# A change to a kernel

A Trainium2 kernel in raw Bass. Each change is traced through the code before it is run; then its result is given, and at the end why.

## The inputs

From the reference program:

~~~python
kernel_name = 'mk_seq_postln_d2_jaxref_r8_4fcd9f'
~~~

The reference program's inputs, by name, type and shape:

~~~text
L0_attn_x: float32 [4, 512, 128]
L0_attn_W_qkv: float32 [384, 128]
L0_attn_W_out: float32 [128, 128]
L0_ffn_shared_w1: float32 [512, 128]
L0_ffn_shared_w2: float32 [128, 512]
L0_ffn_experts_w1: float32 [8, 512, 128]
L0_ffn_experts_w2: float32 [8, 128, 512]
L0_ffn_gate_w: float32 [8, 128]
L1_attn_norm_w: float32 [128]
L1_attn_W_in: float32 [128, 512]
L1_attn_conv_w: float32 [256, 1, 4]
L1_attn_W_x: float32 [256, 96]
L1_attn_W_dt: float32 [64, 256]
L1_attn_b_dt: float32 [256]
L1_attn_A_log: float32 [256, 16]
L1_attn_D_param: float32 [256]
L1_attn_W_out: float32 [256, 128]
L1_ffn_w_router: float32 [128, 8]
L1_ffn_w_gate: float32 [8, 128, 512]
L1_ffn_w_up: float32 [8, 128, 512]
L1_ffn_w_down: float32 [8, 512, 128]
L1_ffn_ws_gate: float32 [128, 512]
L1_ffn_ws_up: float32 [128, 512]
L1_ffn_ws_down: float32 [512, 128]
~~~

## The kernel

This version passes the check below. Parts that the changes do not touch are left out, as marked.

~~~python
import numpy as np
import concourse.bass as bass
from concourse import mybir
from contextlib import ExitStack, contextmanager
F32 = mybir.dt.float32
BF16 = mybir.dt.bfloat16
I32 = mybir.dt.int32
U32 = mybir.dt.uint32
ALU = mybir.AluOpType
ACT = mybir.ActivationFunctionType
AXX = mybir.AxisListType.X
ds = bass.ds
P = 128
D = 128
NB = 4
S = 512
QT = S // P
T = NB * S
NT = T // P
NE = 8
HID = 512
HB = HID // P
ROUTED = (2 * T + NE * (P - 1)) // P
PAIRS = 2 * NT
RING = 8
BACK = 4 * T
EI = 256
EH = EI // P
NS = 16
KC = 4
DTR = 64
BC = 2 * NS
LN_EPS = 1e-5
RMS_EPS = 1e-6
SCALE = float(D) ** -0.5
NEVER = -3.0e38
class Steps:
    def __init__(self, eng, sem):
        self.eng, self.sem, self.n, self.marks = eng, sem, 0, 0
    def mark(self, ins):
        ins.then_inc(self.sem, 1)
        self.n = self.n + 1
        self.marks += 1
    def link(self, ins):
        self.mark(ins)
        self.eng.wait_ge(self.sem, self.n)
    @contextmanager
    def loop(self, lo, hi, per):
        base, before = self.n, self.marks
        with self.eng.Fori(0, hi - lo) as i:
            self.n = base + i * per
            yield i + lo
            assert self.marks - before == per, (self.marks - before, per)
        self.n = base + (hi - lo) * per
class Share:
    def __init__(self, sem, base):
        self.sem, self.base = sem, base
    def at(self, n):
        return self.sem, n + self.base
def build(nc, a, out):
    ctx = ExitStack()
    with ctx:
        def sb(name, shape, dt=F32):
            return ctx.enter_context(nc.sbuf_tensor(name, shape, dt))
        def sem(name):
            return ctx.enter_context(nc.semaphore(name))
        xn_rows = nc.dram_tensor("xn_rows", (T, D), F32).ap()
        y_choice = nc.dram_tensor("y_choice", (2 * T, D), F32).ap()
        bc_rows = nc.dram_tensor("bc_rows", (NB * NS, 2 * S), F32).ap()
# ... lines 70 to 72 left out
        before = sb("before", [P, P])
# ... lines 74 to 102 left out
        shift = sb("shift", [P, QT])
        half = sb("half", [P, 2, NT])
        eps = sb("eps", [P, 2, NT])
        logits = sb("logits", [P, NT, NE])
        rank8 = sb("rank8", [P, NE]); rank8i = sb("rank8i", [P, NE], I32)
        slot_row = sb("slot_row", [P, ROUTED]); slot_rowi = sb("slot_rowi", [P, ROUTED], I32)
        eq = sb("eq", [P, NT, NE]); sc = sb("sc", [P, NT, NE]); l2 = sb("l2", [P, NT, NE])
        oh = [sb(f"oh{k}", [P, NT, NE]) for k in range(2)]
        mm = [sb(f"mm{k}", [P, NT]) for k in range(2)]
        ms = [sb(f"ms{k}", [P, NT]) for k in range(2)]
        mask = sb("mask", [P, NE, NT])
        gap = sb("gap", [P, NT]); egap = sb("egap", [P, NT]); den = sb("den", [P, NT]); zsum = sb("zsum", [P, NT])
        gates = [sb(f"gates{k}", [P, NT]) for k in range(2)]
        carry = sb("carry", [P, NE, NT])
        incl = sb("incl", [P, NE, NT])
        cnt_i = sb("cnt_i", [P, NE], I32); cnt = sb("cnt", [P, NE]); ends = sb("ends", [P, NE]); offs = sb("offs", [P, NE])
        pos = sb("pos", [P, NT, NE]); posk = sb("posk", [P, NT, NE]); posf = sb("posf", [P, 2, NT])
        posi = sb("posi", [P, PAIRS], I32); lane_i = sb("lane_i", [P, PAIRS], I32); slot_i = sb("slot_i", [P, PAIRS], I32)
        lane = sb("lane", [P, PAIRS], BF16); slot_of = sb("slot_of", [P, PAIRS], BF16)
        counti = sb("counti", [P, P], I32); count_up = sb("count_up", [P, P], BF16)
        group_i = sb("group_i", [P, PAIRS], I32); group_no = sb("group_no", [P, PAIRS], BF16)
        row_i = sb("row_i", [P, 1], I32); row_no = sb("row_no", [P, 1])
        slot_ef = sb("slot_ef", [P, ROUTED])
        held = sb("held", [P, ROUTED]); vacant = sb("vacant", [P, ROUTED])
        held_i = sb("held_i", [P, ROUTED], U32); source = sb("source", [P, ROUTED], U32)
        dest = sb("dest", [P, ROUTED], U32)
        slot_e = sb("slot_e", [P, ROUTED], I32)
        xin = [rows[:, (QT + k) * D:(QT + k + 1) * D] for k in range(4)] + [normed[:, k, :] for k in range(4)]
        xT = [sb(f"xT{k}", [P, P]) for k in range(2)]
        wide = sb("wide", [P, 8 * HID])
        th, ga, hs, hT = ([wide[:, (2 * j + k) * HID:(2 * j + k + 1) * HID] for k in range(2)] for j in range(4))
        yout = [sb(f"yout{k}", [P, D]) for k in range(4)] + [pre[:, k, :] for k in range(4)]
        work = sb("work", [P, 12 * 1024])
        def area(at, *shape):
            n = int(np.prod(shape))
            v = work[:, at:at + n]
            if len(shape) == 2:
                v = v.rearrange("p (a b) -> p a b", a=shape[0])
            return v
        past = area(11792, ROUTED, NE)
        xb = area(0, QT, D)
        xbT = area(512, S)
# ... lines 145 to 148 left out
        mx = area(6656, QT); nmx = area(6660, QT); rs = area(6664, QT); rinv = area(6668, QT)
        lane_oh = area(2048, 2048).bitcast(BF16).rearrange("p (g r) -> p g r", g=PAIRS)
        slot_oh = area(4096, PAIRS * ROUTED // 2).bitcast(BF16).rearrange("p (g s) -> p g s", g=PAIRS)
        marks = area(4736, PAIRS * ROUTED).bitcast(BF16).rearrange("p (g c s) -> p g c s", g=PAIRS, c=2)
        sT = [area(6720 + 2048 * k, HB, S) for k in range(2)]
        base = [wide[:, 0:T], area(0, T)]
# ... lines 155 to 169 left out
        def halves_in(w, at):
            return w[:, at:at + EH * S].rearrange("p (h t) -> p h t", h=EH)
# ... lines 172 to 176 left out
        ps = ctx.enter_context(nc.psum_tensor("ps", [P, 8, 512], F32))
        def bank(k, n=512):
            return ps[:, k, 0:n]
        dbu = ps[:, 1:3, :]
        du = ps[:, 4:6, :]
        LOOSE = (0, 3)
        def tile_of(ap, t):
            return ap[:, ds(t * D, D)]
        def x_tile(t):
            return x_all[:, ds(t * D, D)]
        def x_seq(b):
            return x_all[:, ds(b * QT * D, QT * D)].rearrange("p (q w) -> p q w", w=D)
        def tiles(ap):
            return ap.rearrange("p (q d) -> p q d", d=D)
        def layers(name, per_layer):
            s = sem(name)
            return [Share(s, l * per_layer) for l in range(2)]
        def fetches(k):
            return (ROUTED - k + RING - 1) // RING
        ld_x = sem("ld_x"); ld_gate = sem("ld_gate"); ld_att = sem("ld_att"); ld_f0 = sem("ld_f0"); ld_f1 = sem("ld_f1"); ld_ss = sem("ld_ss")
        consts = sem("consts"); diag_set = sem("diag_set")
        w_ps = sem("w_ps"); w_set = sem("w_set")
        pool_step = sem("pool_step"); dve_step = sem("dve_step"); act_step = sem("act_step")
        xb_loaded = sem("xb_loaded"); xbT_ps = sem("xbT_ps"); xbT_set = sem("xbT_set")
        qm_ps = sem("qm_ps"); qmT_set = sem("qmT_set"); v_ps = sem("v_ps"); v_set = sem("v_set")
        scores_ps = sem("scores_ps"); nmax_set = sem("nmax_set"); probs_set = sem("probs_set")
        pT_ps = sem("pT_ps"); pT_set = sem("pT_set"); ctx_ps = sem("ctx_ps"); ctx_added = sem("ctx_added")
        stats_set = layers("stats_set", NB); rstd_set = layers("rstd_set", NB)
        normed_set = layers("normed_set", NB); kept = layers("kept", NB)
        xs_stored = layers("xs_stored", 16 * NB)
        nT_ps = layers("nT_ps", NB); nT_set = layers("nT_set", NB)
        logit_ps = layers("logit_ps", NB); logits_set = layers("logits_set", NB)
        mask_set = layers("mask_set", 1); count_ps = layers("count_ps", 1)
        counts_taken = layers("counts_taken", 1)
        gap_set = layers("gap_set", 1); egap_set = layers("egap_set", 1)
        onehot_set = layers("onehot_set", 1); table_ps = layers("table_ps", 1)
        expert_set = layers("expert_set", 1); idx_set = layers("idx_set", 1)
        sh_ps = layers("sh_ps", NB * HB); gate_set = layers("gate_set", 0); sT_set = layers("sT_set", NB * HB)
        sy_ps = layers("sy_ps", NB); base_set = layers("base_set", NB)
        xin_loaded_ = [layers(f"xin_loaded{k}", 16 * fetches(k)) for k in range(RING)]
        xin_loaded = [[r[l] for r in xin_loaded_] for l in range(2)]
        x_ps = layers("x_ps", ROUTED); xT_set = layers("xT_set", ROUTED)
        h_ps = layers("h_ps", ROUTED); th_set = layers("th_set", 0)
        hs_set = layers("hs_set", ROUTED); hT_ps = layers("hT_ps", ROUTED)
        hT_set = layers("hT_set", ROUTED); y_ps = layers("y_ps", ROUTED)
        yout_set = layers("yout_set", ROUTED)
        ys_sent_ = [layers(f"ys_sent{k}", 16 * fetches(k)) for k in range(RING)]
        ys_sent = [[r[l] for r in ys_sent_] for l in range(2)]
        gathered_ = [layers(f"gathered{k}", NB // 2 * 32) for k in range(2)]
        gathered = [[r[l] for r in gathered_] for l in range(2)]
        fix_mid = sem("fix_mid")
        var_set = layers("var_set", 2)
        std_set = layers("std_set", 2); layer_out = layers("layer_out", NB)
        out_stored = sem("out_stored")
        taps_ps = sem("taps_ps"); taps_set = sem("taps_set"); bias_set = sem("bias_set"); pull_set = sem("pull_set"); rms_set = sem("rms_set")
# ... lines 232 to 244 left out
        def slot_steps(step):
            for i in range(-2, ROUTED + 1):
                step(i)
        before_ps, tiles_ps = (ps[:, 0, P + k * NT * NE:P + (k + 1) * NT * NE] for k in range(2))
        GROUPS = (((0, 1), (1, NB)), tuple((b, b + 1) for b in range(NB)))
        def valid(i, n=ROUTED):
            return 0 <= i < n
        def wait_pos(eng, s, value):
            if value <= 0:
                return
            eng.wait_ge(*s.at(value))
        @block.sync
        def _(sp):
            def load_seq(b):
                if not isinstance(b, int):
                    sp.wait_ge(xbT_ps, b)
                sp.dma_start(xb, a["x"][ds(b * S, S), :].rearrange("(q p) d -> p q d", p=P)).then_inc(xb_loaded, 16)
            def load_weights(done, *pairs):
                for dst, name in pairs:
                    sp.dma_start(dst[:], a[name]).then_inc(done, 16)
# ... lines 265 to 275 left out
            def keep_rows(l, b):
                sp.wait_ge(*normed_set[l].at(b + 1))
                sp.dma_start(xn_rows[ds(b * S, S), :].rearrange("(q p) d -> p q d", p=P),
                             x_seq(b) if l else normed[:, :, :]).then_inc(xs_stored[l].sem, 16)
# ... lines 280 to 295 left out
            def spread_rows(b):
# ... lines 297 to 301 left out
                for j in range(NS):
# ... lines 303 to 305 left out
                    if n >= 4:
                        sp.wait_ge(hc_set, n - 3)
                    sp.dma_start(bc_all[j % 4], bc_rows[n:n + 1, :].to_broadcast([P, 2 * S])).then_inc(bc_loaded[j % 4], 16)
            for b in range(NB):
                spread_rows(b)
# ... lines 311 to 317 left out
        def _(pe):
# ... lines 319 to 325 left out
            def project(b):
                pe.wait_ge(xb_loaded, b * 16 + 16)
                for q in range(QT):
                    last = tr(ps[:, 6, q * P:(q + 1) * P], xb[:, q, :], ident[:, :])
                last.then_inc(xbT_ps, 1)
                pe.wait_ge(xbT_set, b + 1)
                mm_(bank(5), wqk[:, :], xbT, start=True, stop=True).then_inc(qm_ps, 1)
                for q in range(QT):
                    last = mm_(ps[:, 6, q * P:(q + 1) * P], xbT[:, q * P:(q + 1) * P], wvo[:, :], start=True, stop=True)
                last.then_inc(v_ps, 1)
            def turn_rows(l, b):
                pe.wait_ge(*normed_set[l].at(b + 1))
                for q in range(QT):
                    last = tr(ps[:, 5, q * P:(q + 1) * P], normed[:, q, :], ident[:, :])
                last.then_inc(nT_ps[l].sem, 1)
            def score_rows(l, b):
                pe.wait_ge(*nT_set[l].at(b + 1))
                for q in range(QT):
                    last = mm_(ps[:, 6, q * NE:(q + 1) * NE], nT_all[:, b * S + q * P:b * S + (q + 1) * P], gate[l][:, :],
                               start=True, stop=True)
                last.then_inc(logit_ps[l].sem, 1)
                pe.wait_ge(*logits_set[l].at(b + 1))
            def router(l, b):
                turn_rows(l, b)
                score_rows(l, b)
# ... lines 351 to 365 left out
            def shared_down(l, b):
                pe.wait_ge(*sT_set[l].at((b + 1) * HB))
                if b >= 2:
                    pe.wait_ge(*base_set[l].at(b - 1))
                for q in range(QT):
                    for j in range(HB):
                        last = mm_(ps[:, 2 + b % 2, q * P:(q + 1) * P], sT[b % 2][:, j, q * P:(q + 1) * P],
                                   (wd if l else w2)[:, NE * HID + j * D:NE * HID + (j + 1) * D], start=(j == 0), stop=(j == HB - 1))
                last.then_inc(sy_ps[l].sem, 1)
# ... lines 375 to 381 left out
                def turn(q):
                    pe.wait_ge(probs_set, b * QT + (q + 1))
                    if q > 0 or not first:
                        pe.wait_ge(pT_set, b * QT + q)
                    for k in range(QT):
                        last = tr(ps[:, 7, k * P:(k + 1) * P], probs[:, q, k * P:(k + 1) * P], ident[:, :])
                    last.then_inc(pT_ps, 1)
                def context(q):
                    pe.wait_ge(pT_set, b * QT + (q + 1))
                    if q == 0 and not first:
                        pe.wait_ge(ctx_added, b)
                    for k in range(QT):
                        last = mm_(ps[:, 4, q * P:(q + 1) * P], pT[q % 2][:, k * P:(k + 1) * P],
                                   tile_of(v_all, b * QT + k), start=(k == 0), stop=(k == QT - 1))
                    last.then_inc(ctx_ps, 1)
# ... lines 397 to 408 left out
            attend(NB - 1, False, True)
            pe.wait_ge(ld_f0, 32)
            shared_up(0, 0, (0, 1, 2))
            turn_rows(0, NB - 1)
            shared_up(0, 0, (3,))
            score_rows(0, NB - 1)
            def moe(l):
                wa, wb, wc = ((w1, None, w2), (wg, wu, wd))[l]
                hbank = (4, 6)
                pe.wait_ge(*((ld_f0, 32), (ld_f1, 48))[l])
                def counts():
                    pe.wait_ge(*mask_set[l].at(1))
                    if l == 0:
                        pe.wait_ge(*sT_set[0].at(HB))
                    flat = mask[:, :, :].rearrange("p e t -> p (e t)")
                    mm_(before_ps, before[:, :], flat, start=True, stop=True)
                    mm_(tiles_ps, ones[:, :], flat, start=True, stop=True).then_inc(count_ps[l].sem, 1)
                def table():
                    pe.wait_ge(*onehot_set[l].at(1))
                    for g in range(PAIRS):
                        last = mm_(ps[:, 1, 0:2 * ROUTED], lane_oh[:, g, :], marks[:, g, :, :].rearrange("p c s -> p (c s)"),
                                   start=(g == 0), stop=(g == PAIRS - 1))
                    last.then_inc(table_ps[l].sem, 1)
                if l == 0:
                    shared_up(l, 1, (0, 1, 2))
                else:
                    shared_up(l, 0, (3,))
                counts()
                shared_up(l, 1, (3,) if l == 0 else range(HB))
                shared_down(l, 0)
                if l == 0:
                    shared_up(l, 2)
                    shared_down(l, 1)
                    table()
                    shared_up(l, 3)
                else:
                    shared_up(l, 2, (0, 1))
                    table()
                    shared_down(l, 1)
# ... lines 448 to 455 left out
                def expert_of(i):
                    if i not in expert:
                        expert[i] = pe.value_load(slot_e[0:1, i:i + 1], min_val=0, max_val=NE * HID)
                    return expert[i]
                def step(i):
# ... lines 461 to 466 left out
                    if valid(h):
# ... lines 468 to 471 left out
                        last = mm_(bank(hbank[0] + p), xT[p][:, :], wa[:, ds(e, HID)], start=True, stop=True)
                        if wb is not None:
                            last = mm_(bank(hbank[1] + p), xT[p][:, :], wb[:, ds(e, HID)], start=True, stop=True)
                        last.then_inc(h_ps[l].sem, 1)
# ... lines 476 to 494 left out
            pe.wait_ge(diag_set, 2 + EH)
            pe.wait_ge(*yout_set[0].at(ROUTED))
            for k in range(2):
                mm_(bank(6 + k), ones[:, :], tap_diag[:, k * 512:(k + 1) * 512], start=True, stop=True)
            mm_(ps[0:DTR + 1, LOOSE[1], 0:EI], ones[:, 0:DTR + 1], bias_diag, start=True, stop=True).then_inc(taps_ps, 1)
            pe.wait_ge(*hT_set[0].at(ROUTED))
            shared_down(0, 2)
            pe.wait_ge(bias_set, 1)
            shared_down(0, 3)
            def turn_xn(x):
                pe.wait_ge(xn_set, x + 1)
                if x == 1:
                    pe.wait_ge(delta_set, 1)
                if x >= 2:
                    pe.wait_ge(zs_set, x * EH)
                if x >= 3:
                    pe.wait_ge(*nT_set[1].at(x - 2))
                for q in range(QT):
                    last = tr(ps[:, LOOSE[0], q * P:(q + 1) * P], xn[:, q, :], ident[:, :])
                last.then_inc(xn_ps, 1)
            def convolve(x, h):
                pe.wait_ge(xnT_set, x + 1)
                if x == 0 and h == 0:
                    pe.wait_ge(taps_set, 1)
                    pe.wait_ge(bias_set, 1)
                if x == 0 and h == 1:
                    pe.wait_ge(*base_set[0].at(NB))
                if h == 1 and x >= 2:
                    pe.wait_ge(o_added, x - 1)
                for k in range(KC):
                    last = mm_(bank(LOOSE[h]), w_conv[:, k, h * P:(h + 1) * P], xnT[:, k:k + S], start=(k == 0), stop=(k == KC - 1))
                last.then_inc(conv_ps, 1)
            def project_z(x, h):
                if x > 0:
                    pe.wait_ge(relu_set, x)
                mm_(bank(LOOSE[h] if x > 0 else 6 + h), w_in[:, EI + h * P:EI + (h + 1) * P], xnT[:, KC - 1:KC - 1 + S],
                    start=True, stop=True).then_inc(z_ps, 1)
            def project_low(x):
                pe.wait_ge(xa_set, x * EH + EH)
                for h in range(EH):
                    last = mm_(ps[0:DTR + BC, LOOSE[0], :], w_x[:, h, :], xa[:, h, :], start=(h == 0), stop=(h == EH - 1))
                last.then_inc(low_ps, 1)
            def project_dt(x):
                pe.wait_ge(dts_set, x + 1)
                for h in (1, 0):
                    if h == 0:
                        pe.wait_ge(bc_set, x + 1)
                    last = mm_(bank(LOOSE[h]), w_dt[:, h * P:(h + 1) * P], dts[:, :], start=True, stop=True)
                last.then_inc(dl_ps, 1)
            def project_out(b):
                pe.wait_ge(yg_set, b + 1)
                pe.wait_ge(zs_set, min(b + 2, NB) * EH)
                if b > 0:
                    pe.wait_ge(*logits_set[1].at(b))
                for q in range(QT):
                    for h in range(EH):
                        last = mm_(ps[:, LOOSE[1], q * P:(q + 1) * P], yg[:, h, q * P:(q + 1) * P], w_out[:, h, :],
                                   start=(h == 0), stop=(h == EH - 1))
                last.then_inc(o_ps, 1)
            def turn_normed(b):
                pe.wait_ge(*normed_set[1].at(b + 1))
                pe.wait_ge(zs_set, min(b + 3, NB) * EH)
                if b > 0:
                    pe.wait_ge(*nT_set[1].at(b))
                for q in range(QT):
                    last = tr(ps[:, LOOSE[0], q * P:(q + 1) * P], x_tile(b * QT + q), ident[:, :])
                last.then_inc(nT_ps[1].sem, 1)
            def route_out(b):
                pe.wait_ge(*nT_set[1].at(b + 1))
                pe.wait_ge(o_added, b + 1)
                for q in range(QT):
                    last = mm_(ps[:, LOOSE[1], q * NE:(q + 1) * NE], nT_all[:, b * S + q * P:b * S + (q + 1) * P], gate[1][:, :],
                               start=True, stop=True)
                last.then_inc(logit_ps[1].sem, 1)
            def add_up(n, j):
                pe.wait_ge(hc_set, n + 1)
                for h in range(EH):
                    last = mm_(bank(6 + h), ident[:, :], hc[j % 4][:, h, :], start=False, stop=(j == NS - 1))
                last.then_inc(y_sum, 1)
            def add_skip(b):
                if b > 0:
                    pe.wait_ge(yg_set, b)
                else:
                    pe.wait_ge(zs_set, EH)
                for h in range(EH):
                    mm_(bank(6 + h), d_diag[h][:, :], xa[:, h, :], start=True, stop=False)
# ... lines 581 to 629 left out
        def _(act):
            A = nc.scalar.activation
            steps = Steps(act, act_step)
            def cp(dst, src, **kw):
                return A(dst, src, ACT.Copy, **kw)
            act.wait_ge(w_ps, 1)
            cp(wqk[:, :], bank(5, P)).then_inc(w_set, 1)
            act.wait_ge(w_ps, 2)
            cp(wvo[:, :], bank(6, P)).then_inc(w_set, 1)
            def project(b):
                act.wait_ge(xbT_ps, b + 1)
                cp(xbT, bank(6)).then_inc(xbT_set, 1)
            def values(b):
                act.wait_ge(v_ps, b + 1)
                cp(v_all[:, ds(b * S, S)], bank(6)).then_inc(v_set, 1)
            def router(l, b, k=5):
                act.wait_ge(*nT_ps[l].at(b + 1))
                cp(nT_all[:, b * S:(b + 1) * S], bank(k)).then_inc(nT_set[l].sem, 1)
            def attend(b, first, final):
                def soften(q):
                    act.wait_ge(nmax_set, b * QT + (q + 1))
                    A(probs[:, q, :], bank(q), ACT.Exp, bias=nmx[:, q:q + 1], scale=SCALE,
                      accum_out=rs[:, q:q + 1]).then_inc(probs_set, 1)
                for q in range(QT - 1):
# ... lines 654 to 672 left out
            def shared_silu(l, b, blocks=range(HB)):
                for j in blocks:
                    n = b * HB + j
                    act.wait_ge(*sh_ps[l].at(n + 1))
                    if l == 0:
                        if b >= 2:
                            act.wait_ge(*sy_ps[0].at(b - 1))
                        A(sT[b % 2][:, j, :], bank(4 + j if b else j), ACT.Silu).then_inc(sT_set[0].sem, 1)
                    else:
                        if n >= 2:
                            act.wait_ge(*sT_set[1].at(n - 1))
                        A(th[j % 2], bank(4 + j % 2), ACT.Silu)
                        cp(ga[j % 2], bank(6 + j % 2)).then_inc(gate_set[1].sem, 1)
# ... lines 686 to 689 left out
            def moe(l):
                def exp_gaps():
                    act.wait_ge(*gap_set[l].at(1))
                    A(egap[:, :], gap[:, :], ACT.Exp).then_inc(egap_set[l].sem, 1)
                    if l:
                        act.wait_ge(*gap_set[l].at(2))
                        A(sc[:, :, :], l2[:, :, :], ACT.Exp).then_inc(egap_set[l].sem, 1)
# ... lines 697 to 700 left out
                        act.wait_ge(*h_ps[l].at(h + 1))
                        if l:
                            wait_pos(act, hs_set[l], h - 1)
                            A(th[p], bank(4 + p), ACT.Silu).then_inc(th_set[l].sem, 1)
                        else:
                            wait_pos(act, hT_ps[l], h - 1)
                            A(hs[p], bank(4 + p), ACT.Silu).then_inc(hs_set[l].sem, 1)
                    if valid(t):
                        p = i % 2
                        act.wait_ge(*hT_ps[l].at(t + 1))
                        wait_pos(act, y_ps[l], t - 1)
                        cp(hT[p], bank(2 + p)).then_inc(hT_set[l].sem, 1)
                    if valid(y):
                        q = y % RING
                        act.wait_ge(*y_ps[l].at(y + 1))
                        wait_pos(act, ys_sent[l][q], y // RING * 16)
                        cp(yout[q][:, :], bank(y_bank[l][y % 2], D)).then_inc(yout_set[l].sem, 1)
                shared_silu(l, 1)
                shared_silu(l, 2, (0, 1) if l else range(HB))
                exp_gaps()
                if l:
                    act.wait_ge(*sT_set[1].at(2 * HB + 2))
                else:
                    shared_silu(l, 3)
                slot_steps(step)
            def last_norm(b):
                act.wait_ge(pull_set, b + 2)
                for t in range(b * QT, b * QT + QT):
                    last = A(x_tile(t), tile_of(base[1], t), ACT.Identity, bias=pull[:, t:t + 1], scale=inv2[:, 0, t:t + 1])
                last.then_inc(layer_out[1].sem, 1)
            moe(0)
            act.wait_ge(ld_ss, 16 * 10)
            A(a_neg[:, :], a_log[:, :], ACT.Exp).then_inc(a_set, 1)
            act.wait_ge(taps_ps, 1)
            cp(w_dt[DTR:DTR + 1, :], ps[DTR:DTR + 1, LOOSE[1], 0:EI]).then_inc(bias_set, 1)
            def scale_rows(x):
                if x == 0:
                    act.wait_ge(pull_set, 1)
                    for q in range(QT):
                        last = A(xn[:, q, :], tile_of(base[0], q), ACT.Identity, bias=pull[:, q:q + 1],
                                 scale=inv2[:, 1, q:q + 1])
                else:
                    act.wait_ge(rms_set, 1)
                    act.wait_ge(*layer_out[0].at(x + 1))
                    act.wait_ge(xn_ps, x)
                    for q in range(QT):
                        last = A(xn[:, q, :], x_tile(x * QT + q), ACT.Copy, scale=rms[:, x * QT + q:x * QT + q + 1])
                last.then_inc(xn_set, 1)
            def take_xnT(x):
                act.wait_ge(xn_ps, x + 1)
                A(xnT[:, KC - 1:KC - 1 + S], bank(LOOSE[0]), ACT.Copy, scale=norm_w[:, 0:1]).then_inc(xnT_set, 1)
            def activate(x):
                for h in range(EH):
                    act.wait_ge(conv_ps, x * EH + (h + 1))
                    A(xa[:, h, :], bank(LOOSE[h]), ACT.Silu).then_inc(xa_set, 1)
            def activate_z(x, halves=range(EH)):
                for h in halves:
                    act.wait_ge(z_ps, x * EH + (h + 1))
                    if x >= 2:
                        act.wait_ge(yg_set, x - 1)
                    A(zs[x % 2][:, h, :], bank(LOOSE[h] if x > 0 else 6 + h), ACT.Silu).then_inc(zs_set, 1)
            def take_low(x):
                act.wait_ge(low_ps, x + 1)
                cp(dts[0:DTR, :], ps[0:DTR, LOOSE[0], :]).then_inc(dts_set, 1)
                if x > 0:
                    act.wait_ge(bc_stored, x * 32)
                cp(bc[DTR:DTR + BC, :], ps[DTR:DTR + BC, LOOSE[0], :]).then_inc(bc_set, 1)
            def soft_parts(x):
# ... lines 769 to 773 left out
                act.wait_ge(act_step, steps.n)
                steps.link(A(u2, u1, ACT.Exp, scale=-1.0))
                if x == 0:
                    A(u1, u2, ACT.Identity, bias=1.0).then_inc(soft_one, 1)
                else:
# ... lines 779 to 781 left out
                    steps.link(A(u1, u2, ACT.Identity, bias=1.0))
                    A(u3, u1, ACT.Copy, bias=-1.0).then_inc(soft_one, 1)
            def soft_log(x):
                act.wait_ge(soft_one, x + 1)
                A(u1 if x > 0 else u3, u1, ACT.Ln).then_inc(soft_ln, 1)
            def apply_norm(b):
                act.wait_ge(*rstd_set[1].at(b + 1))
                act.wait_ge(o_added, b + 1)
                for q in range(QT):
                    last = A(x_tile(b * QT + q), pre[:, q, :], ACT.Identity, bias=shift[:, q:q + 1], scale=rstd[:, q:q + 1])
                last.then_inc(normed_set[1].sem, 1)
            def take_du(x):
                act.wait_ge(step_set, x)
                act.wait_ge(dbu_set, x * NS)
                cp(du, u1).then_inc(du_set, 1)
            def decay(n, j):
                if n >= 3:
                    act.wait_ge(st_set, n - 2)
                for h in range(EH):
                    lo = 1 if h else 0
                    last = A(dA[n % 3][:, h, lo:S], delta[n // NS % 2][:, h, lo:S], ACT.Exp, scale=a_neg[:, j + h * NS:j + h * NS + 1])
                last.then_inc(dA_set, 1)
            def states(b):
# ... lines 805 to 847 left out
            moe(1)
            act.wait_ge(*hs_set[1].at(ROUTED))
            shared_silu(1, 2, (2, 3))
            shared_silu(1, 3)
# ... lines 852 to 854 left out
        def _(dve):
            V = nc.vector
            steps = Steps(dve, dve_step)
            link = steps.link
            def take_qm(b):
                dve.wait_ge(qm_ps, b + 1)
                V.tensor_copy(qmT, bank(5)).then_inc(qmT_set, 1)
            def take_logits(l, b, k=6):
                dve.wait_ge(*logit_ps[l].at(b + 1))
                V.tensor_copy(logits[:].rearrange("p t e -> p (t e)")[:, ds(b * QT * NE, QT * NE)],
                              ps[:, k, 0:QT * NE]).then_inc(logits_set[l].sem, 1)
            def norm_stats(done):
                for q in range(QT):
                    steps.mark(V.bn_stats(stats[:, q, :], pre[:, q, :]))
                dve.wait_ge(dve_step, steps.n)
                V.tensor_copy(stats_n[:, :], stats[:, :, 0])
                for q in range(QT - 1):
                    V.bn_aggr(mv[:, q, :], stats[:, q, :])
                done(V.bn_aggr(mv[:, QT - 1, :], stats[:, QT - 1, :]))
            NORM_STEPS = QT
            def norm_apply(l, b):
                dve.wait_ge(*rstd_set[l].at(b + 1))
                for q in range(QT):
                    last = V.tensor_scalar(normed[:, q, :], pre[:, q, :], mv[:, q, 0:1], rstd[:, q:q + 1],
                                           ALU.subtract, ALU.mult)
                last.then_inc(normed_set[l].sem, 1)
            def reuse(l, b):
                dve.wait_ge(*xs_stored[l].at(b * 16 + 16))
                dve.wait_ge(*kept[l].at(b + 1))
            def attend_norm(b, between=lambda: None):
                dve.wait_ge(ctx_ps, b * QT + QT)
                for q in range(QT):
                    last = V.scalar_tensor_tensor(out=pre[:, q, :], in0=ps[:, 4, q * P:(q + 1) * P],
                                                  scalar=rinv[:, q:q + 1], in1=x_tile(b * QT + q),
                                                  op0=ALU.mult, op1=ALU.add)
                last.then_inc(ctx_added, 1)
                dve.wait_ge(ctx_added, b + 1)
                norm_stats(lambda ins: ins.then_inc(stats_set[0].sem, 1))
                between()
                norm_apply(0, b)
            ATT_NORM = NORM_STEPS
            def attend(b, first, final):
                for q in range(QT):
                    dve.wait_ge(scores_ps, b * QT + (q + 1))
                    link(V.reduce_max(mx[:, q:q + 1], bank(q), AXX))
                    V.tensor_scalar(nmx[:, q:q + 1], mx[:, q:q + 1], -SCALE, None, ALU.mult).then_inc(nmax_set, 1)
                if not final:
                    take_qm(b + 1)
# ... lines 903 to 913 left out
            link(V.memset(carry[:, :, 0:1], 0.0))
            link(V.tensor_copy(count_up[:, :], counti[:, :]))
            link(V.tensor_copy(group_no[:, :], group_i[:, :]))
            link(V.tensor_copy(row_no[:, :], row_i[:, :]))
            take_qm(0)
            dve.wait_ge(ld_x, 16)
# ... lines 920 to 923 left out
            def last_but_one():
                take_logits(0, NB - 2)
                reuse(0, NB - 2)
            EARLY = NT - QT
            def top_two(t0, t1, done=link):
                n = t1 - t0
                own = slice(t0, t1)
                def over_e(ap):
                    return ap.unsqueeze(2).to_broadcast([P, n, NE])
                src = logits
                for k in range(2):
                    link(V.reduce_max(mm[k][:, own], src[:, own, :], AXX))
                    link(V.tensor_tensor(eq[:, own, :], src[:, own, :], over_e(mm[k][:, own]), ALU.is_equal))
                    link(V.tensor_tensor(sc[:, own, :], eq[:, own, :], rank8[:, :].unsqueeze(1).to_broadcast([P, n, NE]), ALU.mult))
                    link(V.reduce_max(ms[k][:, own], sc[:, own, :], AXX))
                    link(V.tensor_tensor(oh[k][:, own, :], sc[:, own, :], over_e(ms[k][:, own]), ALU.is_equal))
                    if k == 0:
                        link(V.scalar_tensor_tensor(out=l2[:, own, :].rearrange("p t e -> p (t e)"),
# ... lines 942 to 950 left out
            def moe(l):
                tok_exp = [P, NT, NE]
                def over_e(ap):
                    return ap.unsqueeze(2).to_broadcast(tok_exp)
                def over_t(ap):
                    return ap.unsqueeze(1).to_broadcast(tok_exp)
                def routing():
                    dve.wait_ge(*logits_set[l].at(NB))
# ... lines 959 to 965 left out
                    link(V.tensor_tensor_scan(incl[:, :, :].rearrange(flat), carry[:, :, :].rearrange(flat), tiles_ps,
                                              0.0, ALU.mult, ALU.add))
                    link(V.tensor_scalar(cnt_i[:, :], incl[:, :, NT - 1], float(P - 1), None, ALU.add))
                    link(V.tensor_scalar(cnt_i[:, :], cnt_i[:, :], 7, None, ALU.arith_shift_right))
                    link(V.tensor_scalar(cnt[:, :], cnt_i[:, :], float(P), None, ALU.mult))
                    link(V.tensor_tensor_scan(ends[:, :], ones[:, 0:NE], cnt[:, :], 0.0, ALU.mult, ALU.add))
                    link(V.tensor_tensor(offs[:, :], ends[:, :], cnt[:, :], ALU.subtract))
                    link(V.tensor_tensor(incl[:, :, :].rearrange(flat), incl[:, :, :].rearrange(flat), tiles_ps, ALU.subtract))
                    V.tensor_tensor(pos[:, :, :], incl[:, :, :].rearrange("p e t -> p t e"),
                                    before_ps.rearrange("p (e t) -> p t e", e=NE), ALU.add).then_inc(counts_taken[l].sem, 1)
                    dve.wait_ge(*counts_taken[l].at(1))
                    link(V.tensor_tensor(pos[:, :, :], pos[:, :, :], over_t(offs[:, :]), ALU.add))
                    for k in range(2):
                        link(V.tensor_tensor(posk[:, :, :], pos[:, :, :], oh[k][:, :, :], ALU.mult))
                        link(V.reduce_sum(posf[:, k, :], posk[:, :, :], AXX))
                    link(V.tensor_copy(posi[:, :], posf[:, :, :].rearrange("p k t -> p (k t)")))
                    V.tensor_scalar(lane_i[:, :], posi[:, :], P - 1, None, ALU.bitwise_and)
                    link(V.tensor_scalar(slot_i[:, :], posi[:, :], 7, None, ALU.arith_shift_right))
                    V.tensor_copy(lane[:, :], lane_i[:, :])
                    link(V.tensor_copy(slot_of[:, :], slot_i[:, :]))
                    by_lane, by_slot = [P, PAIRS, P], [P, PAIRS, ROUTED]
                    link(V.tensor_tensor(slot_oh, slot_of[:, :].unsqueeze(2).to_broadcast(by_slot),
                                         count_up[:, 0:ROUTED].unsqueeze(1).to_broadcast(by_slot), ALU.is_equal))
                    V.tensor_tensor(marks[:, :, 0, :], slot_oh, group_no[:, :].unsqueeze(2).to_broadcast(by_slot), ALU.mult)
                    V.tensor_scalar(marks[:, :, 1, :], slot_oh, row_no[:, 0:1], None, ALU.mult)
                    V.tensor_tensor(lane_oh, lane[:, :].unsqueeze(2).to_broadcast(by_lane),
                                    count_up[:, :].unsqueeze(1).to_broadcast(by_lane), ALU.is_equal).then_inc(onehot_set[l].sem, 1)
                    shp = [P, ROUTED, NE]
                    link(V.tensor_tensor(past[:, :, :], slot_row[:, :].unsqueeze(2).to_broadcast(shp),
                                         ends[:, :].unsqueeze(1).to_broadcast(shp), ALU.is_ge))
                    link(V.reduce_sum(slot_ef[:, :], past[:, :, :], AXX))
                    V.tensor_scalar(slot_e[:, :], slot_ef[:, :], float(NE - 1), float(HID),
                                    ALU.min, ALU.mult).then_inc(expert_set[l].sem, 1)
                    dve.wait_ge(*table_ps[l].at(1))
                    V.tensor_copy(vacant[:, :], ps[:, 1, ROUTED:2 * ROUTED])
                    link(V.tensor_scalar(held[:, :], ps[:, 1, 0:ROUTED], float(P), None, ALU.mult))
                    link(V.tensor_tensor(held[:, :], held[:, :], vacant[:, :], ALU.add))
                    link(V.tensor_scalar(held_i[:, :], held[:, :], -1.0, 0.0, ALU.add, ALU.max))
                    link(V.tensor_scalar(source[:, :], held_i[:, :], T - 1, None, ALU.bitwise_and))
                    link(V.tensor_scalar(vacant[:, :], held[:, :], 0.0, float(BACK), ALU.is_equal, ALU.mult))
                    V.scalar_tensor_tensor(out=dest[:, :], in0=held[:, :], scalar=-1.0, in1=vacant[:, :],
                                           op0=ALU.add, op1=ALU.add).then_inc(idx_set[l].sem, 1)
                def gating():
                    dve.wait_ge(*egap_set[l].at(1))
                    if l:
                        dve.wait_ge(*egap_set[l].at(2))
                        link(V.reduce_sum(zsum[:, :], sc[:, :, :], AXX))
                        link(V.tensor_scalar(zsum[:, :], zsum[:, :], 1e-8, 1.0, ALU.mult, ALU.add))
                        link(V.tensor_tensor(den[:, :], zsum[:, :], egap[:, :], ALU.add))
                    else:
                        link(V.tensor_scalar(den[:, :], egap[:, :], 1.0, None, ALU.add))
                    link(V.reciprocal(gates[0][:, :], den[:, :]))
                    link(V.tensor_tensor(gates[1][:, :], gates[0][:, :], egap[:, :], ALU.mult))
                def step(i):
                    x, h = i + 2, i + 1
                    if valid(x):
                        p = i % 2
                        dve.wait_ge(*x_ps[l].at(x + 1))
                        wait_pos(dve, h_ps[l], x - 1)
                        V.tensor_copy(xT[p][:, :], bank(x_bank[l][p], P)).then_inc(xT_set[l].sem, 1)
                    if l and valid(h):
                        p = h % 2
                        dve.wait_ge(*th_set[l].at(h + 1))
                        wait_pos(dve, hT_ps[l], h - 1)
                        V.tensor_tensor(hs[p], th[p], bank(6 + p), ALU.mult).then_inc(hs_set[l].sem, 1)
# ... lines 1031 to 1044 left out
            def add_base(l, b):
                dve.wait_ge(*sy_ps[l].at(b + 1))
                dve.wait_ge(*(normed_set if l else kept)[l].at(b + 1))
                V.tensor_tensor(tiles(base[l][:, b * S:(b + 1) * S]), x_seq(b), tiles(bank(2 + b % 2)),
                                ALU.add).then_inc(base_set[l].sem, 1)
# ... lines 1050 to 1064 left out
            def variances(l, g):
                first, end = GROUPS[l][g]
                dve.wait_ge(dve_step, steps.n)
                v = all_mv[:, first * QT:end * QT, 1]
                V.tensor_scalar(spread[:, 1, first * QT:end * QT], v, 1.0 + RMS_EPS, RMS_EPS * LN_EPS, ALU.mult, ALU.add)
                V.tensor_scalar(spread[:, 0, first * QT:end * QT], v, LN_EPS, None, ALU.add).then_inc(var_set[l].sem, 1)
            def pull_mean(l, g):
                first, end = GROUPS[l][g]
                own = slice(first * QT, end * QT)
                dve.wait_ge(*std_set[l].at(g + 1))
                V.scalar_tensor_tensor(out=pull[:, own], in0=all_mv[:, own, 0], scalar=-1.0, in1=inv2[:, 1 - l, own],
                                       op0=ALU.mult, op1=ALU.mult).then_inc(pull_set, 1)
# ... lines 1077 to 1092 left out
            dve.wait_ge(a_set, 1)
            link(V.tensor_scalar(a_neg[:, :], a_neg[:, :], -1.0, None, ALU.mult))
            dve.wait_ge(taps_ps, 1)
            V.memset(xnT[:, 0:KC - 1], 0.0)
            V.tensor_tensor(w_conv[:, :, :], ps[:, 6:8, :].rearrange("p b (k e) -> p (b k) e", e=EI),
                            w_in[:, 0:EI].unsqueeze(1).to_broadcast([P, KC, EI]), ALU.mult).then_inc(taps_set, 1)
            def hand_over():
                dve.wait_ge(soft_one, 1)
                link(V.scalar_tensor_tensor(out=u2, in0=u1, scalar=-1.0, in1=u2, op0=ALU.add, op1=ALU.subtract))
                dve.wait_ge(soft_ln, 1)
                link(V.tensor_tensor(u2, u3, u2, ALU.subtract))
                V.scalar_tensor_tensor(out=delta[0], in0=ps[:, LOOSE[0]:LOOSE[1] + 1:LOOSE[1] - LOOSE[0], :], scalar=0.0, in1=u2,
                                       op0=ALU.max, op1=ALU.add).then_inc(delta_set, 1)
                dve.wait_ge(delta_set, 1)
                link(V.tensor_tensor(du, delta[0], xa, ALU.mult))
            def gate_sum(b):
                dve.wait_ge(y_sum, b * NS + NS)
                dve.wait_ge(zs_set, b * EH + EH)
                V.tensor_tensor(yg, ps[:, 6:8, :], zs[b % 2], ALU.mult).then_inc(yg_set, 1)
            def add_residual(b):
                dve.wait_ge(o_ps, b + 1)
                if b > 0:
                    dve.wait_ge(*normed_set[1].at(b))
                V.scalar_tensor_tensor(out=pre[:, :, :], in0=x_seq(b), scalar=2.0,
                                       in1=tiles(bank(LOOSE[1])), op0=ALU.mult, op1=ALU.add).then_inc(o_added, 1)
                dve.wait_ge(o_added, b + 1)
                norm_stats(lambda ins: ins.then_inc(stats_set[1].sem, 1))
            def state(n, j, between):
# ... lines 1121 to 1123 left out
                if n >= NS and j == 0:
                    dve.wait_ge(du_set, n // NS)
                V.tensor_tensor(dbu, du, bc_all[j % 4][:, 0:S].unsqueeze(1).to_broadcast([P, EH, S]), ALU.mult)\
                    .then_inc(dbu_set, 1)
                between()
# ... lines 1129 to 1136 left out
            def states(b):
                after, before = b > 0, b < NB - 1
                for j in range(NS):
                    def between():
                        if after and j == 1:
                            gate_sum(b - 1)
                        if after and j == 4:
                            add_residual(b - 1)
                        if after and j == 15:
                            take_logits(1, b - 1, LOOSE[1])
                    state(b * NS + j, j, between)
# ... lines 1148 to 1170 left out
        def _(pool):
            G = nc.gpsimd
# ... lines 1173 to 1188 left out
            G.iota(counti[:, :], pattern=[[1, P]], base=0, channel_multiplier=0).then_inc(consts, 1)
            G.iota(group_i[:, :], pattern=[[1, PAIRS]], base=0, channel_multiplier=0).then_inc(consts, 1)
            G.iota(row_i[:, :], pattern=[[1, 1]], base=1, channel_multiplier=1).then_inc(consts, 1)
            G.iota(slot_rowi[:, :], pattern=[[P, ROUTED]], base=0, channel_multiplier=0).then_inc(consts, 1)
            def diagonals():
                pool.wait_ge(ld_ss, 16 * 10)
                pool.wait_ge(*kept[0].at(NB))
                pool.wait_ge(*nT_set[0].at(NB))
                G.tensor_tensor(tap_diag.rearrange("p (k h e) -> p k h e", k=KC, h=EH),
                                ident[:, :].unsqueeze(1).unsqueeze(1).to_broadcast([P, KC, EH, P]),
                                conv[:, :, :].rearrange("p h k -> p k h").unsqueeze(3).to_broadcast([P, KC, EH, P]),
                                ALU.mult).then_inc(diag_set, 1)
                G.tensor_tensor(bias_diag.rearrange("p (h e) -> p h e", h=EH),
                                ident[:, :].unsqueeze(1).to_broadcast([P, EH, P]),
                                b_dt[:, :].unsqueeze(2).to_broadcast([P, EH, P]), ALU.mult).then_inc(diag_set, 1)
                for h in range(EH):
                    G.tensor_scalar(d_diag[h][:, :], ident[:, :], d_par[:, h:h + 1], None, ALU.mult)\
                        .then_inc(diag_set, 1)
            def inverse_std(l, b):
                pool.wait_ge(*stats_set[l].at(b + 1))
                link(G.tensor_tensor(mv[:, :, 1], mv[:, :, 1], eps[:, 0, 0:QT], ALU.add))
                pw = G.tensor_tensor(rstd[:, :], mv[:, :, 1], half[:, 0, 0:QT], ALU.pow)
                if l == 0:
                    pw.then_inc(rstd_set[l].sem, 1)
                else:
                    link(pw)
                    link(G.tensor_tensor(shift[:, :], mv[:, :, 0], rstd[:, :], ALU.mult))
                    G.tensor_scalar(shift[:, :], shift[:, :], -1.0, None, ALU.mult).then_inc(rstd_set[l].sem, 1)
            def inverse_group(l, g):
                first, end = GROUPS[l][g]
                own = slice(first * QT, end * QT)
                pool.wait_ge(*var_set[l].at(g + 1))
                some = slice(0, 2 - l)
                G.tensor_tensor(inv2[:, some, own], spread[:, some, own], half[:, some, own], ALU.pow).then_inc(std_set[l].sem, 1)
            def shared_mult(b, blocks=range(HB)):
                for j in blocks:
                    pool.wait_ge(*gate_set[1].at(b * HB + j + 1))
                    if b >= 2:
                        pool.wait_ge(*sy_ps[1].at(b - 1))
                    G.tensor_tensor(sT[b % 2][:, j, :], th[j % 2], ga[j % 2], ALU.mult).then_inc(sT_set[1].sem, 1)
            def norm_attention():
                def one(b):
                    inverse_std(0, b)
                    pool.wait_ge(*normed_set[0].at(b + 1))
                    G.tensor_copy(x_seq(b), normed[:, :, :]).then_inc(kept[0].sem, 1)
                one(0)
                with steps.loop(1, NB, 1) as b:
                    one(b)
# ... lines 1237 to 1249 left out
            def states(b):
                size = step_size(b + 1)
                for j in range(NS):
# ... lines 1253 to 1257 left out
                    G.tensor_tensor(hc[j % 4], st[n % 3],
                                    bc_all[j % 4][:, S:2 * S].unsqueeze(1).to_broadcast([P, EH, S]), ALU.mult).then_inc(hc_set, 1)
                    if j == 4 and b > 0:
                        inverse_std(1, b - 1)
                    if j in (8, 10, 11, 12) and b < NB - 1:
                        next(size)
            def state_space():
                for g in range(2):
                    inverse_group(0, g)
                for b in range(NB):
                    states(b)
                inverse_std(1, NB - 1)
            def moe(l):
# ... lines 1271 to 1277 left out
                pool.wait_ge(*xs_stored[l].at(16 * NB))
                for i in range(ROUTED + RING):
                    if i < ROUTED:
                        if i >= RING:
                            pool.wait_ge(*x_ps[l].at(i - RING + 1))
                        G.indirect_dma_start(out=xin[i % RING][:, :], out_offset=None, in_=xn_rows,
                                             in_offset=bass.IndirectOffsetOnAxis(ap=source[:, i:i + 1], axis=0))\
                            .then_inc(xin_loaded[l][i % RING].sem, 16)
# ... lines 1286 to 1299 left out
def kernel(**inputs):
# ... lines 1301 to 1331 left out
    args = {k: nc.dram_tensor(f"in_{k}", v.shape, mybir.dt.from_np(v.dtype), kind="ExternalInput").ap()
            for k, v in put.items()}
    out = nc.dram_tensor("out", (T, D), F32, kind="ExternalOutput").ap()
# ... lines 1335 to 1338 left out
~~~

## The check

Each version is built for the chip and then run in the instruction-level simulator with its race detector on. The run must end, and the outputs must be finite and agree with the reference within bounds. A version can fail by a data race, a semaphore race, a deadlock, NaN or inf, wrong values, a read of memory that it has not written, or a refusal by the build. The simulator fills memory that was never written with NaN and refuses most reads of bytes that still belong to an earlier tile.

## Change 1, to the kernel above

~~~diff
--- before.py
+++ after.py
@@ -24,6 +24,7 @@
 PAIRS = 2 * NT
 RING = 8
 BACK = 4 * T
+GROUP_PARTS = 4
 EI = 256
 EH = EI // P
 NS = 16
@@ -118,7 +119,7 @@
         cnt_i = sb("cnt_i", [P, NE], I32); cnt = sb("cnt", [P, NE]); ends = sb("ends", [P, NE]); offs = sb("offs", [P, NE])
         pos = sb("pos", [P, NT, NE]); posk = sb("posk", [P, NT, NE]); posf = sb("posf", [P, 2, NT])
         posi = sb("posi", [P, PAIRS], I32); lane_i = sb("lane_i", [P, PAIRS], I32); slot_i = sb("slot_i", [P, PAIRS], I32)
-        lane = sb("lane", [P, PAIRS], BF16); slot_of = sb("slot_of", [P, PAIRS], BF16)
+        lane = sb("lane", [P, PAIRS]); slot_of = sb("slot_of", [P, PAIRS], BF16)
         counti = sb("counti", [P, P], I32); count_up = sb("count_up", [P, P], BF16)
         group_i = sb("group_i", [P, PAIRS], I32); group_no = sb("group_no", [P, PAIRS], BF16)
         row_i = sb("row_i", [P, 1], I32); row_no = sb("row_no", [P, 1])
@@ -209,7 +210,7 @@
         mask_set = layers("mask_set", 1); count_ps = layers("count_ps", 1)
         counts_taken = layers("counts_taken", 1)
         gap_set = layers("gap_set", 1); egap_set = layers("egap_set", 1)
-        onehot_set = layers("onehot_set", 1); table_ps = layers("table_ps", 1)
+        slots_set = layers("slots_set", 1); onehot_set = layers("onehot_set", GROUP_PARTS + 1); table_ps = layers("table_ps", 1)
         expert_set = layers("expert_set", 1); idx_set = layers("idx_set", 1)
         sh_ps = layers("sh_ps", NB * HB); gate_set = layers("gate_set", 0); sT_set = layers("sT_set", NB * HB)
         sy_ps = layers("sy_ps", NB); base_set = layers("base_set", NB)
@@ -424,8 +425,9 @@
                     mm_(before_ps, before[:, :], flat, start=True, stop=True)
                     mm_(tiles_ps, ones[:, :], flat, start=True, stop=True).then_inc(count_ps[l].sem, 1)
                 def table():
-                    pe.wait_ge(*onehot_set[l].at(1))
                     for g in range(PAIRS):
+                        if g % (PAIRS // GROUP_PARTS) == 0:
+                            pe.wait_ge(*onehot_set[l].at(g // (PAIRS // GROUP_PARTS) + 2))
                         last = mm_(ps[:, 1, 0:2 * ROUTED], lane_oh[:, g, :], marks[:, g, :, :].rearrange("p c s -> p (c s)"),
                                    start=(g == 0), stop=(g == PAIRS - 1))
                     last.then_inc(table_ps[l].sem, 1)
@@ -716,6 +718,8 @@
                         wait_pos(act, ys_sent[l][q], y // RING * 16)
                         cp(yout[q][:, :], bank(y_bank[l][y % 2], D)).then_inc(yout_set[l].sem, 1)
                 shared_silu(l, 1)
+                act.wait_ge(*slots_set[l].at(1))
+                A(marks[:, :, 1, :], slot_oh, ACT.Copy, scale=row_no[:, 0:1]).then_inc(onehot_set[l].sem, 1)
                 shared_silu(l, 2, (0, 1) if l else range(HB))
                 exp_gaps()
                 if l:
@@ -983,13 +987,15 @@
                     link(V.tensor_scalar(slot_i[:, :], posi[:, :], 7, None, ALU.arith_shift_right))
                     V.tensor_copy(lane[:, :], lane_i[:, :])
                     link(V.tensor_copy(slot_of[:, :], slot_i[:, :]))
-                    by_lane, by_slot = [P, PAIRS, P], [P, PAIRS, ROUTED]
-                    link(V.tensor_tensor(slot_oh, slot_of[:, :].unsqueeze(2).to_broadcast(by_slot),
-                                         count_up[:, 0:ROUTED].unsqueeze(1).to_broadcast(by_slot), ALU.is_equal))
+                    by_slot = [P, PAIRS, ROUTED]
+                    V.tensor_tensor(slot_oh, slot_of[:, :].unsqueeze(2).to_broadcast(by_slot),
+                                    count_up[:, 0:ROUTED].unsqueeze(1).to_broadcast(by_slot), ALU.is_equal).then_inc(slots_set[l].sem, 1)
+                    dve.wait_ge(*slots_set[l].at(1))
                     V.tensor_tensor(marks[:, :, 0, :], slot_oh, group_no[:, :].unsqueeze(2).to_broadcast(by_slot), ALU.mult)
-                    V.tensor_scalar(marks[:, :, 1, :], slot_oh, row_no[:, 0:1], None, ALU.mult)
-                    V.tensor_tensor(lane_oh, lane[:, :].unsqueeze(2).to_broadcast(by_lane),
-                                    count_up[:, :].unsqueeze(1).to_broadcast(by_lane), ALU.is_equal).then_inc(onehot_set[l].sem, 1)
+                    for g in range(PAIRS):
+                        hot = V.tensor_scalar(lane_oh[:, g, :], count_up[:, :], lane[:, g:g + 1], None, ALU.is_equal)
+                        if (g + 1) % (PAIRS // GROUP_PARTS) == 0:
+                            hot.then_inc(onehot_set[l].sem, 1)
                     shp = [P, ROUTED, NE]
                     link(V.tensor_tensor(past[:, :, :], slot_row[:, :].unsqueeze(2).to_broadcast(shp),
                                          ends[:, :].unsqueeze(1).to_broadcast(shp), ALU.is_ge))
~~~

### Trace

1. The hunks, in order.
 - Constant `GROUP_PARTS = 4`.
 - `lane` goes from BF16 to F32, shape [P, PAIRS].
 - New semaphore `slots_set`, 1 per layer; `onehot_set` goes from 1 to `GROUP_PARTS + 1` per layer.
 - PE `table()`: one wait on `onehot_set` becomes a wait every `PAIRS // GROUP_PARTS` groups; it reads `lane_oh`, `marks`, and writes bank 1.
 - ACT `moe`: after `shared_silu(l, 1)`, a wait on `slots_set` and an ACTIVATE from `slot_oh` to `marks[:, :, 1, :]`, incrementing `onehot_set`.
 - DVE `routing`: `slot_oh` now increments `slots_set`; the second half of `marks` leaves DVE; `lane_oh` is built by 32 `tensor_scalar` instructions, some of which increment `onehot_set`.

2. Numbers. NT = 2048 / 128 = 16, so PAIRS = 32. ROUTED = (4096 + 8 * 127) // 128 = 5112 // 128 = 39. `PAIRS // GROUP_PARTS` = 8. DVE increments `onehot_set` at g = 7, 15, 23, 31: four times. ACT increments it once. The sum is 5, matching the layer stride 5. Layer 1 has base 5 and ends at 10. `slots_set` gets 1 per layer, with targets 1 and 2. The counts agree.

3. New DVE operands. `lane[:, g:g + 1]` is a [P, 1] pointer scalar, now F32, and `count_up` is BF16 with integers 0 to 127, exact in BF16. The output `lane_oh[:, g, :]` is 128 BF16 elements in SBUF. Comparison in fp32 gives 0 or 1. As the Trainium skill on VectorE scalar operands puts it, each is one value per partition converted to fp32, so the result equals the old broadcast. Is `lane` visible when read? It is written by `V.tensor_copy(lane[:, :], lane_i[:, :])`, followed by `link(V.tensor_copy(slot_of...))` and then by `slot_oh` with `dve.wait_ge(*slots_set[l].at(1))`; the wait sits on a later instruction of the same in-order engine. The growth is 64 bytes per partition; a total cannot be formed from the printed lines.

4. New ACT operands. `slot_oh` holds 32 * 39 = 1248 BF16 in words 4096 to 4719 of `work`; `marks` occupies words 4736 to 5983. The two do not overlap. `row_no` holds 1 to 128, exact in BF16. It was linked on DVE long before `slots_set` rises. `ACT.Copy` with a pointer scale also occurs in `scale_rows`. ACT writes c = 1 runs and DVE writes c = 0 runs, each 39 elements (78 bytes), interleaved but disjoint. No conflict there.

5. Can the ACT wait on `slots_set` deadlock? In layer 0, PE runs `shared_up(l, 1, (0, 1, 2))`, `counts()`, then `shared_up(l, 1, (3,))`. ACT only needs those products to leave `shared_silu(0, 1)`. DVE needs `count_ps`, whose printed waits are `mask_set` and `sT_set[0].at(HB)`, the latter from block 0. So DVE reaches `slot_oh` without anything ACT does after its new wait, as far as the printed lines show. `exp_gaps` comes later, but its consumer `gating` is a separate function; its call place is left out. In layer 1, PE issues `shared_up(l, 2, (0, 1))` before `table()`, which needs banks 4 to 7 freed, and that belongs to block 1, already done by ACT. No cycle is visible. The body of `shared_up` is left out.

6. The waits in `table()`. By hand:
 - g = 0: waits `onehot_set[l].at(2)`.
 - g = 8: waits at(3).
 - g = 16: waits at(4).
 - g = 24: waits at(5).
 The intent for g = 0 is one from ACT (`marks[:, :, 1, :]`) and one from DVE (`lane_oh` groups 0 to 7). Does anything force ACT's increment to be among the first two? DVE's increments depend only on DVE itself after `slots_set`; no DVE line waits for ACT's write. ACT's increment depends on `slots_set` and on ACT having left `shared_silu(l, 1)`. The two streams are unordered.

7. An adverse schedule in layer 0. DVE finishes groups 0 to 15 and the semaphore stands at 2 with ACT's instruction still running or unissued. PE passes the g = 0 wait and issues a matmul that reads both halves of `marks[:, 0, :, :]`, the second half not written. Values 3 and 4 can likewise be reached as DVE 3 or 4 without ACT. Only the last target, 5, needs all increments.

8. Might another PE wait already order ACT's write before `table()`? PE's `shared_down(0, 1)` waits `sT_set[0].at(8)`, which ACT satisfies with `shared_silu(0, 1)`, before the new ACTIVATE in its queue. Blocks of `sT` for b = 2 come after the ACTIVATE, but in layer 0 `shared_down(0, 2)` is far later, after the expert steps, and `shared_up(l, 3)` comes after `table()`. In layer 1, `table()` stands even before `shared_down(1, 1)`. Nothing printed closes it. ACT's queue is FIFO, which orders ACT alone and gives PE nothing.

9. Does the opposite order also break something? If ACT comes first, the values are 1 (ACT), 2 (DVE g = 7), 3, 4, 5, and each wait means what was intended. So wait 2 can be met either by {ACT, DVE 1} or by {DVE 1, DVE 2}: different increments for the same wait. A numeric run with a fast ACT would give correct values, yet the semaphore remains ambiguous on every schedule.

10. Reuse after the table. The last wait requires all 5, so `table_ps` follows ACT's read of `slot_oh` and its write of `marks`. Later users ordered behind `table_ps` or `idx_set` stay protected. The layer 1 increments also follow this, so layers do not mix: DVE waits `table_ps[0]` before leaving layer 0 routing, and ACT's first increment of layer 1 needs `slots_set` 2.

11. Weighing. Types, shapes, totals and the visible dependency cycle all hold. The fault is `onehot_set`, raised by two unordered engines, with PE waiting for intermediate values 2, 3 and 4. That is an ambiguous semaphore wait whatever the timing. The consequent unordered access of PE to `marks[:, :, 1, :]` against ACT's write is a data race of the same origin, but the wait itself is met first and is ambiguous on every schedule. Wrong values or stale reads would need the adverse timing. The forecast is a semaphore race at the g = 0 wait of `table()` in layer 0.

Verdict before the run: it fails with a semaphore race (chance of passing: 4 in 100).

### Result

The version failed with a semaphore race.

~~~text
SemaphoreRace: PE (I-677) waits for semaphore $142 onehot_set >= 2, which can be met by DVE (I-7007) (incremented it to 1), Activation (I-5540) (incremented it to 2) and also by DVE (I-7007) (incremented it to 1), DVE (I-7015) (incremented it to 3): on hardware the wait may pass after either.
~~~

## Trying a fix

Steps 6, 7 and 9 found this fault. PE (I-677) wants `onehot_set` >= 2, reached by DVE I-7007 plus either Activation I-5540 or DVE I-7015. A repair must count the ACTIVATE separately, so that each DVE part keeps its meaning.

~~~diff
--- before.py
+++ after.py
@@ -211,5 +211,6 @@
         counts_taken = layers("counts_taken", 1)
         gap_set = layers("gap_set", 1); egap_set = layers("egap_set", 1)
-        slots_set = layers("slots_set", 1); onehot_set = layers("onehot_set", GROUP_PARTS + 1); table_ps = layers("table_ps", 1)
+        slots_set = layers("slots_set", 1); marks_set = layers("marks_set", 1)
+        onehot_set = layers("onehot_set", GROUP_PARTS); table_ps = layers("table_ps", 1)
         expert_set = layers("expert_set", 1); idx_set = layers("idx_set", 1)
         sh_ps = layers("sh_ps", NB * HB); gate_set = layers("gate_set", 0); sT_set = layers("sT_set", NB * HB)
@@ -426,7 +427,8 @@
                     mm_(tiles_ps, ones[:, :], flat, start=True, stop=True).then_inc(count_ps[l].sem, 1)
                 def table():
+                    pe.wait_ge(*marks_set[l].at(1))
                     for g in range(PAIRS):
                         if g % (PAIRS // GROUP_PARTS) == 0:
-                            pe.wait_ge(*onehot_set[l].at(g // (PAIRS // GROUP_PARTS) + 2))
+                            pe.wait_ge(*onehot_set[l].at(g // (PAIRS // GROUP_PARTS) + 1))
                         last = mm_(ps[:, 1, 0:2 * ROUTED], lane_oh[:, g, :], marks[:, g, :, :].rearrange("p c s -> p (c s)"),
                                    start=(g == 0), stop=(g == PAIRS - 1))
@@ -720,5 +722,5 @@
                 shared_silu(l, 1)
                 act.wait_ge(*slots_set[l].at(1))
-                A(marks[:, :, 1, :], slot_oh, ACT.Copy, scale=row_no[:, 0:1]).then_inc(onehot_set[l].sem, 1)
+                A(marks[:, :, 1, :], slot_oh, ACT.Copy, scale=row_no[:, 0:1]).then_inc(marks_set[l].sem, 1)
                 shared_silu(l, 2, (0, 1) if l else range(HB))
                 exp_gaps()
~~~

Each semaphore now has one raising engine. `marks_set` reaches 1 and 2 over the layers; `onehot_set` reaches 4 and 8, and PE waits for 1 to 4, then 5 to 8. Layer 1 increments follow `table_ps` of layer 0. One more semaphore is needed, and the total cannot be counted from the printed lines. A left-out wait could still expose a deadlock or a race on `work`, but the visible order makes a pass likely. Chance of passing: 88 in 100.

The patched version passed the check.

The run confirms that the patched version builds, ends and passes the race detector and the value comparison; it was not run on a chip. The patch cures the fault. It gives up nothing that the change set out to do: ACT still writes half of `marks`, and PE still takes the groups in parts of 8. The wait on `marks_set` adds no order beyond what is needed, since the first matmul reads `marks[:, 0, :, :]` and so needs ACT's write. The "must" in the reasoning before the patch is too strict: letting DVE wait for ACT's increment before its own first one would also leave each wait with one meaning (not run). The `marks_set` wait and the lowered targets were tested only together.

## Why change 1 failed

The check's rule decides the case: where all increments are 1, as here, an increment that a wait does not count must be ordered after the wait, or after the increments that the wait counts. DVE's second increment (I-7015) is ordered neither after PE's wait nor after ACT's increment, so it can stand in for ACT's. Before the change, DVE alone wrote `marks` and `lane_oh`, and a single increment, on the last of these writes, let PE into `table()`.

A chip could be harmed (not run): the Trainium skill's overview says engines run in parallel and synchronize only through semaphores. If ACT is late, PE can multiply by an unwritten or stale `marks[:, :, 1, :]`, and the slot table can come out wrong.

The trace in hindsight. Steps 6 and 9 decided it, and both hold: the targets 2, 3, 4, 5 against one ACT and four DVE increments, and the two sets that can meet the first target. Steps 5 and 8 lean on the left-out body of `shared_up`. The patched version keeps the ACT wait on `slots_set` and passes, which settles the deadlock doubt of step 5 for the simulator. The data race on `marks[:, :, 1, :]` in steps 7 and 11 has the same origin; the patched version lacks it, because PE waits for `marks_set`.

To carry over. When two engines raise one semaphore, as here after part of a producer's work moved to another engine, check for each wait value whether more than one set of increments can reach it. Where all increments are 1 and the two are not ordered, only the full total, among the wait values of that semaphore, proves that both have finished.
